# A change to a kernel

A Trainium2 kernel in raw Bass. Each change is traced through the code before it is run; then its result is given, and at the end why.

## The inputs

The reference program's inputs, by name, type and shape:

~~~text
x: float32 [3125, 64]
src: int32 [103125]
dst: int32 [103125]
edge_attr_64: float32 [103125, 64]
edge_weight: float32 [103125]
L0_gnn_W_full: float32 [192, 128]
L0_gnn_b_full: float32 [128]
L0_gnn_bn1_g: float32 [128]
L0_gnn_bn1_b: float32 [128]
L0_gnn_bn2_g: float32 [64]
L0_gnn_bn2_b: float32 [64]
L1_gnn_W: float32 [64, 64]
L1_gnn_b: float32 [64]
~~~

## The kernel

This version passes the check below. Parts that the changes do not touch are left out, as marked.

~~~python
import numpy as np
import concourse.bass as bass
from concourse import mybir
from contextlib import ExitStack
from functools import partial
P = 128
SLOTS = 8
GROUP = P * SLOTS
HALF = GROUP // 2
WIN = 64
WINB = 64
WINH = 32
EPS = 1e-5
CAP = 40.0
def build_gnn(nc, x, src, dst, edge_attr, w_full, b_full, bn1_g, bn1_b, bn2_g, bn2_b, w1, b1, out):
# ... lines 16 to 19 left out
    D = 2 * F
    NG = -(-E // GROUP)
    NFULL = E // GROUP
    TAIL = E - NFULL * GROUP
    PAIRS = NFULL // 2
# ... lines 25 to 46 left out
    def pipelined(eng, parts, full):
        longest = max(lag for _, lag in parts)
        fill = max(2, longest + longest % 2)
        assert full % 2 == 0 and full > fill
        def straight(steps):
            for k in steps:
                for fn, lag in parts:
                    if 0 <= k - lag <= full:
                        fn((k - lag) // 2, (k - lag) % 2, k - lag, k - lag == full)
        straight(range(fill))
        with eng.Fori(fill // 2, full // 2) as j:
            for parity in range(2):
                for fn, lag in parts:
                    u = (parity - lag) % 2
                    fn(j + (parity - lag - u) // 2, u, 2 * j + (parity - lag), False)
        straight(range(full, full + 1 + longest))
# ... lines 63 to 79 left out
    TAIL_LOADS = sum((full > 0) + (rest > 0) for _, full, rest in tail_halves)
# ... lines 81 to 86 left out
    with ctx:
# ... lines 88 to 113 left out
        def when_fits(eng, emit, flag=fits_i):
            fits = eng.value_load(flag[0:1, 0:1], min_val=0, max_val=1)
            with eng.If(fits == 1):
                emit(False)
            with eng.Else():
                emit(True)
        with ExitStack() as st:
# ... lines 121 to 143 left out
            with nc.Block() as block:
# ... lines 145 to 180 left out
                def _(v):
# ... lines 182 to 219 left out
                    for k, limit in enumerate((WINH - 0.5, WIN - 0.5, 0.5)):
                        last = nc.vector.tensor_scalar(flag[:, k:k + 1], flag[:, k:k + 1], float(limit), None, ALU.is_lt)
# ... lines 222 to 257 left out
        with ExitStack() as st:
# ... lines 259 to 290 left out
            def groups(eng, group):
                with eng.Fori(0, PAIRS) as i:
                    for u in range(2):
                        group(i, u, 2 * i + u, False)
                group(PAIRS, 0, NFULL, True)
            with nc.Block() as block:
                @block.sync
                def _(sp):
                    def stage(general):
                        def group(i, u, g, tail):
# ... lines 301 to 305 left out
                            if not general:
# ... lines 307 to 311 left out
                            if not general:
# ... lines 313 to 319 left out
                            if general:
# ... lines 321 to 327 left out
                        pipelined(sp, [(group, 0)], NFULL)
                    when_fits(sp, stage)
# ... lines 330 to 342 left out
                def _(v):
# ... lines 344 to 346 left out
                    def keys(i, u, g, tail):
                        loads = 16 * (TAIL_LOADS if tail else 1)
                        v.wait_ge(idx_in[u], 16 * i + loads)
                        v.wait_ge(dedge_in[u], 16 * i + loads)
# ... lines 351 to 389 left out
                    def stage(general):
                        def hot(scalar, u, place):
                            return nc.vector.tensor_scalar(hot_t[:, place, :], d_row[:, u, :], scalar, None, ALU.is_equal)
                        def nodes_at_dst(i, u, g, tail):
# ... lines 394 to 402 left out
                            if general:
# ... lines 404 to 410 left out
                        if general:
                            pipelined(v, [(nodes_at_dst, 0), (statistics, 1)], NFULL)
                        else:
                            pipelined(v, [(nodes_at_dst, 0), (statistics, 1), (keys, 0), (shared_node(0), 1), (hots(0), 0),
                                          (shared_node(1), 1), (hots(1), 0)], NFULL)
                    when_fits(v, stage)
                @block.scalar
                def _(a):
# ... lines 419 to 442 left out
                    def stage(general):
                        pipelined(a, [(transposed, 0), (totals, 0)] if general else
                                  [(transposed, 0), (counts, 1), (totals, 0)], NFULL)
                    when_fits(a, stage)
                    a.wait_ge(tot_out[0], 16 * (PAIRS + 2))
                    a.wait_ge(tot_out[1], 16 * (PAIRS + 1))
                @block.tensor
                def _(pe):
# ... lines 451 to 455 left out
                    def stage(general):
# ... lines 457 to 459 left out
                        def group(i, u, g, tail):
# ... lines 461 to 470 left out
                            if general:
                                def window(r, stop):
                                    pe.wait_ge(hot_ready, g * NWB + r + 1)
                                    pe.wait_ge(bwin_in[0], 16 * (g * NWB + r) + 16)
                                    rows_at_dst(u, 0, 0, stop)
                                    rows_at_dst(u, 0, 1, stop).then_inc(win_used, 1)
                                settle(pe)
                                with pe.Fori(0, NWB - 1) as r:
                                    window(r, False)
                                window(NWB - 1, True)
                                pe.wait_ge(win_used, g * NWB + NWB + 1)
                                pe.sem_inc(tot_ps, 2)
                            else:
                                pe.wait_ge(hot_ready, g + 1)
                                pe.wait_ge(bwin_in[u], 16 * i + 16)
                                for h in range(2):
                                    rows_at_dst(u, u, h, True).then_inc(tot_ps, 1)
                            if not general:
                                for h in range(2):
                                    pe.wait_ge(hot_c, 2 * g + h + 1)
                                    pe.wait_ge(cnt_sb, 2 * g + h + 1)
                                    for k, (a0, b0) in enumerate(HSPLIT):
                                        for s in range(4):
                                            last = nc.tensor.matmul(ps_cnt[h][k][:, :, :], hot_lo[:, h, s, :],
                                                                    hot_key[:, h, s, a0 * WINH:b0 * WINH], start=(s == 0), stop=(s == 3))
                                    last.then_inc(cnt_ps, 1)
                        groups(pe, group)
                    when_fits(pe, stage)
        filt, core = sb("filt", [P, 3]), sb("core", [P, 3])
        with ExitStack() as st:
            mv = sb("mv", [D, 2], fp32, st)
            gb = sb("gb", [D, 2], fp32, st)
            tmp = sb("tmp", [D, 4], fp32, st)
            aff = sb("aff", [D, 3], fp32, st)
            off = sb("off", [D, 2 * n_stats], fp32, st)
            far, size = sb("far", [D, 4], fp32, st), sb("size", [D, 4], fp32, st)
            reach, reach_sb = psum("reach", [1, D], st), sb("reach_sb", [1, 2], fp32, st)
            bound, sq_far, reach_ps = sem("bound"), sem("sq_far"), sem("reach_ps")
            gb_in, bn, rt, aff_out, aff_in = sem("gb_in"), sem("bn"), sem("rt"), sem("aff_out"), sem("aff_in")
            with nc.Block() as block:
                @block.sync
                def _(sp):
                    sp.dma_start(gb[:, 0:1], bn1_g.rearrange("(f a) -> f a", a=1)).then_inc(gb_in, 16)
                    sp.dma_start(gb[:, 1:2], bn1_b.rearrange("(f a) -> f a", a=1)).then_inc(gb_in, 16)
                    sp.wait_ge(bn, 8)
                    sp.dma_start(affine_d[:, :], aff[:, :]).then_inc(aff_out, 16)
                    sp.wait_ge(aff_out, 16)
                    for k in range(2):
                        sp.dma_start(filt[k * F:(k + 1) * F, :], affine_d[0:F, :]).then_inc(aff_in, 16)
                        sp.dma_start(core[k * F:(k + 1) * F, :], affine_d[F:D, :]).then_inc(aff_in, 16)
                    sp.wait_ge(aff_in, 64)
                @block.vector
                def _(v):
                    def step(n, ins):
                        ins.then_inc(bn, 1)
                        v.wait_ge(bn, n)
                    step(1, nc.vector.bn_aggr(mv[:, :], stats[:, :, :].rearrange("f k s -> f (k s)")))
                    step(2, nc.vector.tensor_scalar(tmp[:, 0:1], mv[:, 1:2], EPS, None, ALU.add))
                    v.wait_ge(rt, 1)
                    step(3, nc.vector.reciprocal(tmp[:, 2:3], tmp[:, 1:2]))
                    v.wait_ge(gb_in, 32)
                    step(4, nc.vector.tensor_tensor(aff[:, 0:1], tmp[:, 2:3], gb[:, 0:1], ALU.mult))
                    step(5, nc.vector.tensor_tensor(tmp[:, 3:4], mv[:, 0:1], aff[:, 0:1], ALU.mult))
                    step(6, nc.vector.tensor_tensor(aff[:, 1:2], gb[:, 1:2], tmp[:, 3:4], ALU.subtract))
                    step(7, nc.vector.tensor_scalar(aff[0:F, 0:2], aff[0:F, 0:2], -1.0, None, ALU.mult))
                    step(8, nc.vector.tensor_scalar(aff[:, 2:3], aff[:, 1:2], -1.0, CAP, ALU.mult, ALU.add))
                    def mark(n, ins):
                        ins.then_inc(bound, 1)
                        v.wait_ge(bound, n)
                    sets = stats[:, :, :].rearrange("f k (h c) -> f (k h) c", h=2)
                    mark(1, nc.vector.tensor_scalar(off[:, :], sets[:, :, 1], mv[:, 0:1], None, ALU.subtract))
                    mark(2, nc.vector.tensor_tensor(off[:, :], off[:, :], off[:, :], ALU.mult))
                    nc.vector.tensor_reduce(far[:, 0:1], off[:, :], AX.X, ALU.max).then_inc(bound, 1)
                    mark(4, nc.vector.tensor_reduce(far[:, 1:2], sets[:, :, 2], AX.X, ALU.max))
                    v.wait_ge(sq_far, 1)
                    mark(5, nc.vector.tensor_tensor(far[:, 0:1], far[:, 2:3], far[:, 3:4], ALU.add))
                    nc.vector.tensor_copy(size[:, 1:2], gb[:, 1:2]).then_inc(bound, 1)
                    mark(7, nc.vector.tensor_tensor(size[:, 0:1], far[:, 0:1], aff[:, 0:1], ALU.mult))
                    mark(8, nc.vector.tensor_scalar(size[:, 2:4], size[:, 0:2], -1.0, None, ALU.mult))
                    mark(9, nc.vector.tensor_tensor(size[:, 0:2], size[:, 0:2], size[:, 2:4], ALU.max))
# ... lines 551 to 557 stand in the diff
                    a.wait_ge(bn, 2)
                    nc.scalar.activation(tmp[:, 1:2], tmp[:, 0:1], ACT.Sqrt).then_inc(rt, 1)
                    a.wait_ge(bound, 4)
                    nc.scalar.activation(far[:, 2:4], far[:, 0:2], ACT.Sqrt).then_inc(sq_far, 1)
                @block.tensor
                def _(pe):
                    pe.wait_ge(bound, 10)
                    nc.tensor.transpose(reach[:, :], size[:, 0:1], ident[:, :]).then_inc(reach_ps, 1)
        class WindowSums:
            def __init__(self, name, st, into, rows, places):
                self.into, self.rows = into, rows
                self.d_e = sb(name + "_d_e", [P, 2, SLOTS], i32, st)
                self.rel = sb(name + "_rel", [P, 2, SLOTS], fp32, st)
                self.hot = sb(name + "_hot", [P, places, SLOTS, WIN], fp32, st)
                self.rel_pair = sb(name + "_rel_pair", [P, 2, 2, SLOTS], fp32, st)
                self.ps = [psum(f"{name}_ps{u}", [rows, WIN], st) for u in range(2)]
                self.d_in = [sem(f"{name}_d_in{u}") for u in range(2)]
                self.d_set, self.d_used = sem(name + "_d_set"), sem(name + "_d_used")
                self.rel_ready, self.hot_ready = sem(name + "_rel_ready"), sem(name + "_hot_ready")
                self.summed, self.added = sem(name + "_summed"), sem(name + "_added")
            def start_vector(self, v):
                v.sem_inc(self.d_used, 2)
                v.sem_inc(self.added, 2)
            def start_tensor(self, pe):
                pe.sem_inc(self.summed, 2)
            def load_dst(self, sp, u, g, tail):
                e0 = g * GROUP
                sp.wait_ge(self.d_used, g + 1)
                settle(sp)
                if tail:
                    sp.wait_ge(self.d_set, 1)
                load_by_edge(sp, lambda p, h, q: by_half(self.d_e, u)[p, h, q], dst, g, tail, self.d_in[u])
            def one_hot(self, v, u, place, base, count):
                nc.vector.tensor_scalar(self.rel[:, place, :], self.d_e[:, u, :], base, None, ALU.subtract).then_inc(self.rel_ready, 1)
                v.wait_ge(self.rel_ready, count + 1)
                return nc.vector.tensor_tensor(self.hot[:, place, :, :],
                                               iota_w[:, :].unsqueeze(1).to_broadcast([P, SLOTS, WIN]),
                                               self.rel[:, place, :].unsqueeze(2).to_broadcast([P, SLOTS, WIN]),
                                               ALU.is_equal)
            def dst_arrived(self, v, i, u, g, tail):
                if tail:
                    v.wait_ge(self.d_used, g + 1)
                    nc.vector.memset(self.d_e[:, u, :], -1).then_inc(self.d_set, 1)
                v.wait_ge(self.d_in[u], 16 * i + 16 * (TAIL_LOADS if tail else 1))
            def places_fit(self, v, b, k, last):
                nu = 1 if last else 2
                nc.vector.tensor_tensor(self.rel_pair[:, b, 0:nu, :], dst_at[:, ds(2 * k, nu), :],
                                        base_bc[:, ds(2 * k, nu), 0:1].to_broadcast([P, nu, SLOTS]),
                                        ALU.subtract).then_inc(self.rel_ready, 1)
            def hots_fit(self, v, b, k, last):
                nu = 1 if last else 2
                v.wait_ge(self.summed, 2 * k + 1)
                v.wait_ge(self.rel_ready, k + 1)
                nc.vector.tensor_tensor(self.hot[:, 2 * b:2 * b + nu, :, :].rearrange("p u s w -> p (u s) w"),
                                        iota_w[:, :].unsqueeze(1).to_broadcast([P, nu * SLOTS, WIN]),
                                        self.rel_pair[:, b, 0:nu, :].rearrange("p u s -> p (u s)").unsqueeze(2).to_broadcast([P, nu * SLOTS, WIN]),
                                        ALU.is_equal).then_inc(self.hot_ready, nu)
            def adds_fit(self, v, k, last):
                nu = 1 if last else 2
                firsts = [v.value_load(base_i[0:1, ds(4 * k + 2 * u, 1)], min_val=0, max_val=N - 1) for u in range(nu)]
                for u, first in enumerate(firsts):
                    v.wait_ge(self.summed, 2 * k + u + 3)
                    v.wait_ge(self.added, 2 * k + u + 2)
                    window = self.into[0:self.rows, ds(first, WIN)]
                    nc.vector.tensor_tensor(window, window, self.ps[u][:, :], ALU.add).then_inc(self.added, 1)
            def all_windows(self, v, i, u, g, tail):
                self.dst_arrived(v, i, u, g, tail)
                settle(v)
                with v.Fori(0, NW) as r:
                    k = g * NW + r
                    v.wait_ge(self.added, k + 2)
                    self.one_hot(v, u, 0, win_c[:, ds(r, 1)], k).then_inc(self.hot_ready, 1)
                    v.wait_ge(self.summed, k + 3)
                    window = self.into[0:self.rows, ds(r * WIN, WIN)]
                    nc.vector.tensor_tensor(window, window, self.ps[0][:, :], ALU.add).then_inc(self.added, 1)
                v.sem_inc(self.d_used, 1)
            def products(self, pe, general, lhs, g, b, u):
                def tiles(place, hots):
                    for s in range(SLOTS):
                        last = nc.tensor.matmul(self.ps[place][:, :], lhs(s), self.hot[:, hots, s, :],
                                                start=(s == 0), stop=(s == SLOTS - 1))
                    return last
                if general:
                    settle(pe)
                    with pe.Fori(0, NW) as r:
                        pe.wait_ge(self.hot_ready, g * NW + r + 1)
                        pe.wait_ge(self.added, g * NW + r + 2)
                        tiles(0, 0).then_inc(self.summed, 1)
                else:
                    pe.wait_ge(self.hot_ready, g + 1)
                    pe.wait_ge(self.added, g + 1)
                    tiles(u, 2 * b + u).then_inc(self.summed, 1)
        with ExitStack() as st:
            W2 = [P, 2, 2, HALF]
            Ft, Ct = sb("Ft", W2, fp32, st), sb("Ct", W2, fp32, st)
            low = sb("low", [P, 2, 2, 2, HALF], fp32, st)
            low_f, low_c = low[:, :, 0, :, :], low[:, :, 1, :, :]
            y = sb("y", W2, fp32, st)
            logs = sb("logs", [P, 2, 2, 2, HALF], fp32, st)
            sig, soft = logs[:, :, 0, :, :], logs[:, :, 1, :, :]
            msg_t = sb("msg_t", W2, fp32, st)
            msg = sb("msg", [P, 4, SLOTS, F + 1], fp32, st)
            ps_m = [psum(f"ps_m{q}", [P, 4, P], st) for q in range(4)]
            sums = WindowSums("b", st, agg, F + 1, 4)
            total_in = [sem(f"total_in{b}") for b in range(2)]
            low_f_r, low_c_r, y_r = sem("low_f_r"), sem("low_c_r"), sem("y_r")
            exp_f, exp_c, ln_f, ln_c = sem("exp_f"), sem("exp_c"), sem("ln_f"), sem("ln_c")
            sig_r, soft_r, msg_t_r = sem("sig_r"), sem("soft_r"), sem("msg_t_r")
            msg_ps, msg_sb, ones_set = sem("msg_ps"), sem("msg_sb"), sem("ones_set")
            def evacuated(b, u):
                return (msg[:, 2 * b + u, :, 0:F].rearrange("p (h c) f -> p c h f", h=2),
                        ps_m[2 * b + u][:, :, :].rearrange("p c (h f) -> p c h f", h=2))
            with nc.Block() as block:
                @block.sync
                def _(sp):
                    def load(wide, n, b, k, last):
                        nu = 1 if last else 2
                        if wide:
                            sp.wait_ge(y_r, k + 1)
                            sp.wait_ge(low_c_r, k + 1)
                        else:
                            sp.wait_ge(exp_c, k + 1)
                            sp.wait_ge(exp_f, k + 1)
                        settle(sp)
                        for tile, f0 in ((Ft, 0), (Ct, F)):
                            for h in range(2):
                                from_ = total_d[f0:f0 + F, ds(k * (2 * GROUP), nu * GROUP)].rearrange("f (u h e) -> f h u e", u=nu, h=2)
                                sp.dma_start(tile[h * F:(h + 1) * F, b, 0:nu, :], from_[:, h, :, :]).then_inc(total_in[b], 16)
                    def load_dst(n, b, k, last):
                        nu = 1 if last else 2
                        for u in range(nu):
                            sums.load_dst(sp, u, 2 * k + u, last)
                    def stage(wide):
                        loads = (partial(load, wide), 0)
                        when_fits(sp, lambda general: pipelined(sp, [loads, (load_dst, 1)] if general else [loads], PAIRS))
                    when_fits(sp, stage, bounded_i)
                @block.vector
                def _(v):
                    v.sem_inc(low_c_r, 2)
                    v.sem_inc(soft_r, 2)
                    sums.start_vector(v)
                    def stage(wide, general):
                        def affine(n, b, k, last):
                            nu = 1 if last else 2
                            v.wait_ge(total_in[b], 64 * n + 64)
                            v.wait_ge(exp_c, k + 1)
                            nc.vector.tensor_scalar(low_f[:, b, 0:nu, :], Ft[:, b, 0:nu, :], filt[:, 0:1], filt[:, 2:3],
                                                    ALU.mult, ALU.min).then_inc(low_f_r, 1)
                            nc.vector.tensor_scalar(low_c[:, b, 0:nu, :], Ct[:, b, 0:nu, :], core[:, 0:1], core[:, 2:3],
                                                    ALU.mult, ALU.min).then_inc(low_c_r, 1)
                        def places(n, b, k, last):
                            if not general:
                                sums.places_fit(v, b, k, last)
                        def hots(n, b, k, last):
                            if not general:
                                sums.hots_fit(v, b, k, last)
                        def softplus(n, b, k, last):
                            nu = 1 if last else 2
                            v.wait_ge(ln_c, k + 1)
                            v.wait_ge(y_r, k + 3)
                            nc.vector.tensor_tensor(soft[:, b, 0:nu, :], y[:, b, 0:nu, :], soft[:, b, 0:nu, :],
                                                    ALU.max).then_inc(soft_r, 1)
                        def add(n, b, k, last):
                            if not general:
                                sums.adds_fit(v, k, last)
                                return
                            for u in range(1 if last else 2):
                                sums.all_windows(v, k, u, 2 * k + u, last)
                        def by_edge(n, b, k, last):
                            nu = 1 if last else 2
                            for u in range(nu):
                                v.wait_ge(msg_ps, 2 * k + u + 5)
                                nc.vector.tensor_copy(*evacuated(b, u)).then_inc(msg_sb, 1)
                        pipelined(v, [(softplus, 2), (affine, 0), (add, 3), (places, 1), (hots, 2)] if wide else
                                  [(places, 0), (by_edge, 0), (hots, 0), (add, 1)], PAIRS)
                    when_fits(v, lambda wide: when_fits(v, partial(stage, wide)), bounded_i)
                @block.scalar
                def _(a):
                    a.preload_act_table_set("natural_log_exp_and_others")
                    a.sem_inc(exp_c, 2)
                    a.sem_inc(exp_f, 2)
                    a.sem_inc(ln_f, 2)
                    a.sem_inc(msg_sb, 4)
                    def exps(n, b, k, last):
                        nu = 1 if last else 2
                        a.wait_ge(total_in[b], 64 * n + 64)
                        a.wait_ge(ln_f, k + 1)
                        nc.scalar.activation(low_f[:, b, 0:nu, :], Ft[:, b, 0:nu, :], ACT.Exp, bias=filt[:, 1:2],
                                             scale=filt[:, 0:1]).then_inc(exp_f, 1)
                        nc.scalar.activation(low_c[:, b, 0:nu, :], Ct[:, b, 0:nu, :], ACT.Exp, bias=core[:, 1:2],
                                             scale=core[:, 0:1]).then_inc(exp_c, 1)
                    def both_logs(n, b, k, last):
                        nu = 1 if last else 2
                        a.wait_ge(exp_f, k + 3)
                        a.wait_ge(exp_c, k + 3)
                        a.wait_ge(msg_t_r, k + 1)
                        nc.scalar.activation(logs[:, b, :, 0:nu, :], low[:, b, :, 0:nu, :], ACT.Ln, bias=1.0).then_inc(ln_f, 1)
                    def sigmoid(n, b, k, last):
                        nu = 1 if last else 2
                        a.wait_ge(ln_f, k + 3)
                        nc.scalar.activation(sig[:, b, 0:nu, :], sig[:, b, 0:nu, :], ACT.Exp, scale=-1.0).then_inc(sig_r, 1)
                    def functions(n, b, k, last):
                        nu = 1 if last else 2
                        at = (slice(None), b, slice(0, nu), slice(None))
                        a.wait_ge(low_f_r, k + 1)
                        a.wait_ge(msg_t_r, k + 1)
                        nc.scalar.activation(sig[at], low_f[at], ACT.Exp, bias=filt[:, 1:2]).then_inc(exp_f, 1)
                        a.wait_ge(low_c_r, k + 3)
                        nc.scalar.activation(soft[at], low_c[at], ACT.Exp, bias=core[:, 1:2]).then_inc(exp_c, 1)
                        a.wait_ge(exp_f, k + 3)
                        nc.scalar.activation(sig[at], sig[at], ACT.Ln, bias=1.0).then_inc(ln_f, 1)
                        a.wait_ge(exp_c, k + 3)
                        nc.scalar.activation(soft[at], soft[at], ACT.Ln, bias=1.0).then_inc(ln_c, 1)
                        a.wait_ge(ln_f, k + 3)
                        nc.scalar.activation(sig[at], sig[at], ACT.Exp, scale=-1.0).then_inc(sig_r, 1)
                    def by_edge(n, b, k, last):
                        nu = 1 if last else 2
                        for u in range(nu):
                            a.wait_ge(msg_ps, 2 * k + u + 5)
                            nc.scalar.activation(*evacuated(b, u), ACT.Copy).then_inc(msg_sb, 1)
                    def stage(wide):
                        pipelined(a, [(functions, 0), (by_edge, 1)] if wide else [(exps, 0), (sigmoid, 1), (both_logs, 0)], PAIRS)
                    when_fits(a, stage, bounded_i)
                @block.gpsimd
                def _(pool):
# ... lines 783 to 792 left out
                    def multiply(wide, n, b, k, last):
# ... lines 794 to 796 left out
                        if wide:
# ... lines 798 to 800 left out
                    def stage(wide):
                        product = partial(multiply, wide)
                        pipelined(pool, [(core_affine, 0), (product, 1)] if wide else [(product, 0)], PAIRS)
                    when_fits(pool, stage, bounded_i)
                @block.tensor
                def _(pe):
                    pe.sem_inc(msg_ps, 4)
                    sums.start_tensor(pe)
                    def stage(general):
# ... lines 810 to 818 left out
                        def window_sums(n, b, k, last):
                            nu = 1 if last else 2
                            for u in range(nu):
                                pe.wait_ge(msg_sb, 2 * k + u + 5)
                                sums.products(pe, general, lambda s: msg[:, 2 * b + u, s, :], 2 * k + u, b, u)
                        pipelined(pe, [(transposes, 0), (window_sums, 1)], PAIRS)
                    when_fits(pe, stage)
# ... lines 826 to 829 left out
        with ExitStack() as st:
# ... lines 831 to 847 left out
            with nc.Block() as block:
# ... lines 849 to 862 left out
                def _(v):
# ... lines 864 to 871 left out
                    step(nc.vector.tensor_scalar(deg_max[F:F + 1, 1:2], deg_max[F:F + 1, 0:1], 255.5, None, ALU.is_lt))
# ... lines 873 to 890 left out
                    step(nc.vector.tensor_scalar(T2[:, :, :], T1[:, :, :], CAP, None, ALU.min))
# ... lines 892 to 937 left out
        with ExitStack() as st:
# ... lines 939 to 956 left out
            with nc.Block() as block:
                @block.sync
                def _(sp):
                    def stage(general):
                        if not general:
# ... lines 962 to 967 left out
                        def group(i, u, g, tail):
# ... lines 969 to 973 left out
                            sums.load_dst(sp, u, g, tail)
                        groups(sp, group)
                    when_fits(sp, stage, counted_i)
                @block.gpsimd
                def _(pool):
                    def stage(general):
                        if not general:
# ... lines 981 to 989 left out
                    when_fits(pool, stage, counted_i)
                T_V = 15
                @block.vector
                def _(v):
# ... lines 994 to 1012 left out
                    def stage(general):
                        if not general:
# ... lines 1015 to 1022 left out
                    when_fits(v, stage, counted_i)
                @block.scalar
                def _(a):
                    def stage(general):
                        if general:
# ... lines 1028 to 1043 left out
                    when_fits(a, stage, counted_i)
                @block.tensor
                def _(pe):
                    pe.sem_inc(rows_used, 2)
                    sums.start_tensor(pe)
                    def stage(general):
                        if not general:
# ... lines 1051 to 1065 left out
                        def group(i, u, g, tail):
                            pe.wait_ge(rows_in[u], 16 * SLOTS * i + 16 * SLOTS)
                            sums.products(pe, general, lambda s: R[:, u, s, :], g, 0, u)
# ... lines 1069 to 1071 left out
                    when_fits(pe, stage, counted_i)
# ... lines 1073 to 1124 left out
~~~

## The check

Each version is built for the chip and then run in the instruction-level simulator with its race detector on. The run must end, and the outputs must be finite and agree with the reference within bounds. A version can fail by a data race, a semaphore race, a deadlock, NaN or inf, wrong values, a read of memory that it has not written, or a refusal by the build. The simulator fills memory that was never written with NaN and refuses most reads of bytes that still belong to an earlier tile. The race detector takes semaphore waits and drains, with what follows from them, as order. Queue order serves between TensorE's matmuls and transposes, except in the row-tile case below; on another engine it does not order a compute instruction's write after an earlier compute instruction's read, whatever the distance. It also counts as data races, when nothing orders them, two engines on one PSUM bank and 32-partition quadrant, reads included; two matmuls from different row tiles of one tiling mode into one bank and quadrant; and two Pool instructions in which different Q7 cores both read or both write the same 16 partitions, the cores being counted from each operand's start partition. A wait on an engine's compute instruction covers its earlier compute instructions. Most reads of SBUF or PSUM bytes last written under another tensor's name are refused, padding included.

## Change 1, to the kernel above

~~~diff
--- before.py
+++ after.py
@@ -551,7 +551,7 @@
                     mark(10, nc.vector.tensor_tensor(size[:, 0:1], size[:, 0:1], size[:, 1:2], ALU.add))
                     v.wait_ge(reach_ps, 1)
                     mark(11, nc.vector.tensor_reduce(reach_sb[:, 0:1], reach[:, :], AX.X, ALU.max))
-                    mark(12, nc.vector.tensor_scalar(reach_sb[:, 1:2], reach_sb[:, 0:1], 0.99 * CAP, None, ALU.is_lt))
+                    mark(12, nc.vector.tensor_scalar(reach_sb[:, 1:2], reach_sb[:, 0:1], 0.1 * CAP, None, ALU.is_lt))
                     mark(13, nc.vector.tensor_copy(bounded_i[:, :], reach_sb[:, 1:2]))
                 @block.scalar
                 def _(a):
~~~

### Trace

1. The diff has one hunk. It changes the immediate of the `is_lt` in `mark(12, ...)` from `0.99 * CAP` (39.6) to `0.1 * CAP` (4.0). The instruction, operands, shapes and the `bound` count stay. The result `reach_sb[:, 1:2]` is copied into `bounded_i` by `mark(13, ...)`.

2. Legality and ordering of the line: 4.0 is an fp32 immediate on a `[1, 1]` SBUF operand. `mark(11)` waits on `bound` before the read, and `mark(12)` waits before the copy. No instruction, wait or buffer is added or removed.

3. Meaning of the flag: `reach_sb[:, 0:1]` is the maximum over D features of `|far * aff0| + |beta|`. Here `far` is the root of the largest squared set-mean offset plus the root of the largest `sets[:, :, 2]`. `when_fits` calls `emit(False)` for a flag of 1 and `emit(True)` otherwise, so `bounded_i == 0` selects `wide`.

4. Does the flag flip? The layout of `stats` is left out. If the third field is a set's sum of squared deviations over n elements, the normalised bound is about `|gamma| * sqrt(n)`. That is 16 for n = 256 with gamma near 1, between 4.0 and 39.6. The likely effect is a move from the bounded path to `wide`; otherwise nothing changes. Both branches were already emitted, so the build is the same.

5. All readers use one flag: sync, vector, scalar and gpsimd each pass `bounded_i` to `when_fits`. The tensor engine uses `fits_i` only, and needs `msg_sb` and the message product, which both paths supply.

6. `pipelined` with the vector `wide` list: the longest lag is 3, so `fill` = 4 and `Fori` starts at j = 2. For parity 0, lag 3: u = 1, n = j − 2, k = 2j − 3, giving k = 1 at step 4. This matches `straight`.

7. Reuse of `Ft`/`Ct` slot b: `load` waits `low_c_r >= k + 1`. With the preset of 2, `low_c_r` reaches m + 3 after `affine(m)`, so this is `affine(k − 2)`, the same slot. That wait covers the earlier `low_f` instruction. Trips 0 and 1 pass on the preset. `y_r >= k + 1` fits `softplus`'s `y_r >= k + 3` under a preset of 2. The producer `core_affine` and that preset are in the left-out lines 783 to 792.

8. Reuse of `low`: `affine(k)` waits `total_in[b] >= 64n + 64`, four DMAs of 16 per trip, also on the last. It waits `exp_c >= k + 1`, which is the `soft` Exp of `functions(k − 2)`. That Exp reads `low_c`, and the wait covers the earlier Exp reading `low_f`.

9. `functions(k)`: `low_f_r >= k + 1` (no preset shown) and `low_c_r >= k + 3` both name `affine(k)`. The in-place chain is ordered by `exp_f`, `exp_c`, `ln_f` at k + 3, each preset to 2. Overwriting `sig`/`soft` waits `msg_t_r >= k + 1`, the same wait `both_logs` uses. `softplus(k)` waits `ln_c >= k + 1`, unpreset, so `functions(k)`. The `soft_r` wait of `multiply` is in left-out lines 794 to 800.

10. Evacuation: scalar `by_edge(k)` waits `msg_ps >= 2k + u + 5` (preset 4) and increments `msg_sb`, which `window_sums` meets at `2k + u + 5`. Vector's `by_edge` is absent from the wide list, so only one engine reads `ps_m`. The slot `msg[2b + u]` has no direct wait on its earlier readers, `window_sums(k − 2)`; these precede `transposes(k)` on TensorE, whose matmuls the Trainium skill's "TensorE: Matmul & The Clock Gate" states complete in program order.

11. Reuse of `hot` and `rel_pair`: `hots_fit(k)` waits `summed >= 2k + 1`, only product g = 2k − 4 + 2 = 2k − 2 minus the preset, i.e. 2k − 1 products, covering trip k − 2 fully. At vector step s, `places(s − 1)` overwrites the slot read by `hots(s − 3)` at step s − 1. Before it, `add(s − 3)` waits `summed`, raised by products that waited on `hot_ready` from `hots(s − 3)`, so the order follows. At steps 1 and 2 the slots are fresh.

12. Deadlock? Vector step s needs `functions(s − 2)`, `load(s)` and `window_sums(s − 3)`. `functions(k)` needs `affine(k)` and `multiply(k − 2)`, which needs `softplus(k − 2)`, issued first in step k. Scalar `by_edge(k − 1)` after `functions(k)` needs `multiply(k − 1)`, hence `softplus(k − 1)` at step k + 1, needing `functions(k − 1)` and `core_affine(k − 1)`. TensorE `window_sums(s − 3)` follows `transposes(s − 2)`, needing `softplus(s − 2)`, placed before `add(s − 3)`. No cycle appears.

13. Values: `min(a·x, CAP − b) + b = min(z, 40)`, and exp(40) ≈ 2.4e17 is finite in fp32. Below the cap this equals the bounded path's `exp(a·x + b)`, and `max(y, soft)` returns softplus given `y = z`.

14. Forecast: no fault shows in the printed lines; the stricter threshold selects a path that is valid for more inputs. The riskiest access is the `rel_pair` overwrite, closed by `v.wait_ge(self.summed, 2 * k + u + 3)`. The remaining risk lies in the unseen Pool code. A pass is expected.

Verdict before the run: it passes the check (chance of passing: 88 in 100).

### Result

The version deadlocked.

~~~text
DeadlockException: Deadlock detected!
simulate(): machine quiescent with 5 timeline(s) still parked — deadlock:
  Core 0: DVE waits for SP, SP waits for DVE.
  The program has branches, so an instruction said to be still to come may never run.
  Core 0: DVE is stuck at I-3937 (EventSemaphore, just before kernel.py:704): total_in1 (Sem165) is 64 and must be >= 128. SP I-2796 (DMACopy, kernel.py:685) would add 16, but comes 10 instructions after I-2772, where SP is stuck; 3 more instructions would add to it.
  Core 0: SP is stuck at I-2772 (EventSemaphore, just before kernel.py:67): b_d_used (Sem159) is 2 and must be >= 3. DVE I-3971 (EventSemaphore, just after kernel.py:632) would add 1, but comes 16 instructions after I-3937, where DVE is stuck; 12 more instructions would add to it.
  Core 0: ACT is stuck at I-4599 (EventSemaphore, just before kernel.py:764): low_f_r (Sem166) is 3 and must be >= 4. DVE I-3938 (TensorScalarPtr, kernel.py:704) would add 1, but comes 1 instruction after I-3937, where DVE is stuck; 3 more instructions would add to it.
  Core 0: PL is stuck at I-4737 (EventSemaphore, just before kernel.py:791): total_in1 (Sem165) is 64 and must be >= 128. SP I-2796 (DMACopy, kernel.py:685) would add 16, but comes 10 instructions after I-2772, where SP is stuck; 3 more instructions would add to it.
  Core 0: PE is stuck at I-5007 (RegisterAlu, just before kernel.py:637): b_hot_ready (Sem161) is 0 and must be >= 1. DVE I-3958 (TensorTensor, kernel.py:593) would add 1, but comes 10 instructions after I-3937, where DVE is stuck; 12 more instructions would add to it.
~~~

## Trying a fix

The new threshold selects `wide` together with the general `fits_i` path. SP step 2 runs `load(2)`, then `load_dst(1)`: group 2 waits `b_d_used >= 3`, preset 2, so `all_windows` of group 0 must finish. That is `add(0)`, which the wide vector list (lag 3) places in step 3, after `softplus(1)` and `affine(3)`. `affine(3)` (n = 1) needs `total_in1 >= 128`, but `load(3)` stands behind SP's wait, leaving 64. Pool waits for the same load; ACT's `low_f_r >= 4` and PE's `b_hot_ready >= 1` follow from DVE. The bounded list has add lag 1 and no `affine`, so it escapes. `load(k + 2)` must precede `load_dst(k)`: lag 2 when wide. Changing SP's lag leaves the vector order and tile reuse intact.

~~~diff
--- before.py
+++ after.py
@@ -690,5 +690,5 @@
                     def stage(wide):
                         loads = (partial(load, wide), 0)
-                        when_fits(sp, lambda general: pipelined(sp, [loads, (load_dst, 1)] if general else [loads], PAIRS))
+                        when_fits(sp, lambda general: pipelined(sp, [loads, (load_dst, 2 if wide else 1)] if general else [loads], PAIRS))
                     when_fits(sp, stage, bounded_i)
                 @block.vector
~~~

SP step k + 2 now issues `load(k + 2)` before `load_dst(k)` waits for `add(k - 1)`, so the cycle opens; the destinations still arrive for `add(k)` at vector step k + 3. Lag 2 keeps `fill` at 2, and the last trip still runs. The wait counts are unchanged. The remaining risk is that the wide and general paths together hide a second fault, likely in left-out Pool or TensorE lines, but none shows in the printed ones. Chance of passing: 89 in 100.

The patched version passed the check.

The pass confirms the cause: with `load_dst` at lag 2 in the `wide` branch, the run ends and the outputs agree, so no second fault showed under this check; the patched version was not run on a chip. The cycle is cured, not hidden. No wait is added and the new threshold stays. Given up is one step of lead: in `wide`, SP issues each `load_dst` after one more `load`.

## Why change 1 failed

The deciding rule comes from the code: each engine's waits block in program order, so a producer's wait on a late consumer also holds back every later load in its queue. Before the change this SP line was safe because the bounded path ran, where `add(0)` needs nothing that stands behind SP's wait. The cycle is independent of timing, so a chip taking both branches would hang too (not run); the Trainium skill's "Debugging Trainium Hangs" names unsatisfiable semaphore waits as a cause.

The trace in hindsight. Step 12 went wrong at "No cycle appears." It rightly listed `load(s)` among the needs of vector step s, but it never walked SP's queue, where `load(s)` stands behind `load_dst(s − 2)`. No step followed the inner `when_fits` on `fits_i`, so the `general` branch was not traced. The printed `(load_dst, 1)`, `sp.wait_ge(self.d_used, g + 1)`, the preset in `start_vector` and `v.sem_inc(self.d_used, 1)` in `all_windows`, set against `(add, 3)`, were enough. Which values `fits_i` and `bounded_i` take rests on left-out lines and on the inputs; the messages show that the run took `wide` with `general`.

Step 11 covers `places_fit` and `hots_fit`, which `general` skips. Step 14 is wrong to say that no fault shows in the printed lines and to place the remaining risk in the Pool code; the `rel_pair` overwrite that it calls riskiest did not run in this branch.

To carry over. When a change flips a runtime flag that selects a branch, run the first trips of every engine's queue for each combination with the other branch flags. Where a consumer's pipeline lag differs between branches, check that no producer wait on that consumer stands ahead of a load the consumer needs first.
